# A change to a kernel

A Trainium2 kernel in Tile. Each change is traced through the code before it is run; then its result is given, and at the end why.

## The inputs

The reference program's inputs, by name, type and shape:

~~~text
x: float32 [4, 512, 288]
cond_1152: float32 [4, 288]
L0_cond_P: float32 [288, 64]
L0_cond_W: float32 [2016, 288]
L0_cond_b: float32 [2016]
L1_cond_W_qkv: float32 [288, 864]
L1_cond_b_qkv: float32 [864]
L1_cond_W_proj: float32 [288, 288]
L1_cond_b_proj: float32 [288]
L1_cond_W_fc1: float32 [288, 1152]
L1_cond_b_fc1: float32 [1152]
L1_cond_W_fc2: float32 [1152, 288]
L1_cond_b_fc2: float32 [288]
L1_cond_W_ada: float32 [288, 1728]
L1_cond_b_ada: float32 [1728]
L2_cond_w_qkv: float32 [288, 864]
L2_cond_b_qkv: float32 [864]
L2_cond_w_proj: float32 [288, 288]
L2_cond_b_proj: float32 [288]
L2_cond_qn_g: float32 [18]
L2_cond_qn_b: float32 [18]
L2_cond_kn_g: float32 [18]
L2_cond_kn_b: float32 [18]
L2_cond_w1: float32 [288, 1152]
L2_cond_b1: float32 [1152]
L2_cond_w2: float32 [1152, 288]
L2_cond_b2: float32 [288]
L2_cond_w_ada: float32 [288, 1728]
L2_cond_b_ada: float32 [1728]
L3_cond_w_adaln: float32 [288, 1728]
L3_cond_b_adaln: float32 [1728]
L3_cond_w_qkv: float32 [288, 864]
L3_cond_b_qkv: float32 [864]
L3_cond_w_proj: float32 [288, 288]
L3_cond_b_proj: float32 [288]
L3_cond_w_gate: float32 [288, 4]
L3_cond_w1: float32 [4, 288, 1152]
L3_cond_b1: float32 [4, 1152]
L3_cond_w2: float32 [4, 1152, 288]
L3_cond_b2: float32 [4, 288]
~~~

## The kernel

This version passes the check below. Parts that the changes do not touch are left out, as marked.

~~~python
import itertools
from contextlib import ExitStack
import concourse.bass as bass
import concourse.tile as tile
from concourse import mybir
from concourse._compat import with_exitstack
from concourse.masks import make_identity
F32 = mybir.dt.float32
U32 = mybir.dt.uint32
AF = mybir.ActivationFunctionType
ALU = mybir.AluOpType
AX = mybir.AxisListType
PSUM = bass.MemoryType.PSUM
B, T, C = 4, 512, 288
NT = 4
KC, KP = 3, 96
KW, TAIL, STRIPS = 2, 32, 3
H, HD, HS = 16, 18, 32
VS = HD + 1
NG = 4
HP = 7
QP = HP * HD
QK = 2 * C
NQ = -(-QK // QP)
NO = -(-C // QP)
LO = C - (NO - 1) * QP
FF = 1152
NF = FF // 128
NE = 4
D = 64
NSK = D * (D - 1) // 2
SQUARINGS = 16
ORDER = 10
# ... lines 34 to 39 stand in the diff
@with_exitstack
def cond_seq_kernel(ctx: ExitStack, tc: tile.TileContext, a: dict, out: bass.AP):
    nc = tc.nc
    pinned = [False]
    class InOrder:
        def __init__(self, engine):
            self.engine = engine
        def __getattr__(self, name):
            f = getattr(self.engine, name)
            def call(*args, **kw):
                ins = f(*args, **kw)
                return tc.keep_in_program_order(ins) if pinned[0] else ins
# ... lines 52 to 55 left out
    ctx.enter_context(nc.allow_non_contiguous_dma(reason="small vectors and padded heads"))
    const = ctx.enter_context(tc.tile_pool(name="const", bufs=1))
    wattn = ctx.enter_context(tc.tile_pool(name="wattn", bufs=2))
    wmlp = ctx.enter_context(tc.tile_pool(name="wmlp", bufs=1))
    work = ctx.enter_context(tc.tile_pool(name="work", bufs=2))
    mods = ctx.enter_context(tc.tile_pool(name="mods", bufs=1))
    ps = ctx.enter_context(tc.tile_pool(name="ps", bufs=2, space=PSUM))
    blocks = ctx.enter_context(ExitStack())
    fixed = blocks.enter_context(tc.tile_pool(name="fixed", bufs=1))
    def pmm(name):
        return ps.tile([128, 512], F32, tag="mm", name=name, bufs=3)
    def pbig(name):
        return ps.tile([128, 2, 512], F32, tag="big", name=name)
    def pacc(name):
# ... lines 70 to 78 stand in the diff
        xb = const.tile([128, NT, C], F32, name=f"x{b}")
        nc.scalar.dma_start(xb, a["x"][b].rearrange("(p j) c -> p j c", j=NT))
        x.append(xb)
    ident = const.tile([128, 128], F32, name="ident")
    make_identity(nc, ident)
    ones = const.tile([1, 128], F32, name="ones")
    nc.gpsimd.memset(ones, 1.0)
    eps6 = const.tile([128, 1], F32, name="eps6")
    nc.gpsimd.memset(eps6, 1e-6)
    eps5 = const.tile([128, 1], F32, name="eps5")
    nc.gpsimd.memset(eps5, 1e-5)
    varsel = const.tile([QP, HP, HD], F32, name="varsel")
    nc.gpsimd.memset(varsel, 1.0 / HD)
    for base, mult in ((0, 1), (HD - 1, -1)):
        nc.gpsimd.affine_select(
            out=varsel, in_=varsel, compare_op=ALU.is_ge, fill=0.0, base=base,
            pattern=[[-mult * HD, HP], [0, HD]], channel_multiplier=mult,
        )
    scol = const.tile([QP, NQ], F32, name="scol")
# ... lines 98 to 104 stand in the diff
        return KP + 1 if k == KC - 1 else KP
    def strip(i):
        return slice(i * TAIL, (i + 1) * TAIL)
    WA, WM = [], []
    def load(t, src):
        tc.keep_in_program_order(dma(t, src))
    def load_features(t, src):
        load(t[:, 0:KW, :], src[0:KW * 128].rearrange("(k p) n -> p k n", p=128))
        for i in range(STRIPS):
            load(t[strip(i), KW, :], src[KW * 128:])
    def load_attn(l, w_qkv, b_qkv, w_proj, b_proj):
# ... lines 116 to 120 left out
        brow = wattn.tile([1, QK], F32, tag="brow", name=f"brow{l}", bufs=1)
# ... lines 122 to 150 left out
    def projection_bias(l):
        wqk, wv, wp, brow, bv = WA[l]
        p = pmm(f"p_bv{l}")
        for m in range(NO):
            r = slice(0, QP if m < NO - 1 else LO)
            matmul(p[0:64, :C], bv[r, m, :], wp[r, m, :], start=(m == 0), stop=(m == NO - 1))
        vector.tensor_add(wp[0:64, NO - 1, :], wp[0:64, NO - 1, :], p[0:64, :C])
# ... lines 158 to 162 left out
    def load_mlp(l, w1, b1, w2, pool=None):
        w1, b1, w2 = (a[v] if isinstance(v, str) else v for v in (w1, b1, w2))
        pool = pool or wmlp
        t1 = pool.tile([128, KW + 1, FF], F32, tag="w1", name=f"w1_{l}")
        load_features(t1, w1)
        t4 = pool.tile([128, NF], F32, tag="b1", name=f"b1_{l}")
        load(t4, b1.rearrange("(f p) -> p f", p=128))
# ... lines 170 to 185 stand in the diff
        for t in M:
            nc.gpsimd.memset(t, 0.0)
        nc.gpsimd.memset(oc[0:64, NO - 1, :], 1.0)
        dma(one_row.rearrange("a (b t) -> (a b) t", t=T), oc[0:16, NO - 1, :])
        for i in range(2):
            for t in (Q[i], K[i]):
                t = t.rearrange("p g t -> p (g t)")
                scalar.activation(t, ident[:, 0:1].to_broadcast([128, NG * T]), AF.Copy, scale=0.0)
                yield
            if i == 0:
                dma(zero_row, Q[0][0:4].rearrange("p g t -> p (g t)"))
            dma(K[i].rearrange("(i r) g t -> i r (g t)", r=HS)[:, HD], one_row)
        for i in range(2):
            scalar.activation(VW[i].rearrange("p j n -> p (j n)"),
                              ident[:, 0:1].to_broadcast([128, NT * VW[i].shape[-1]]), AF.Copy, scale=0.0)
# ... lines 201 to 207 stand in the diff
    pt = pmm("p_sc")
    for k in range(KC):
        transpose(pt[:KP, k * B:(k + 1) * B], sc[:, k * KP:(k + 1) * KP], ident[:B, :B])
    nc.vector.tensor_copy(scT[0:KP].rearrange("p k b -> p (k b)"), pt[:KP, :KC * B])
    modT = []
    grow = const.tile([6 * B, C], F32, name="grow")
    gbias = const.tile([6 * B, C], F32, name="gbias")
# ... lines 215 to 220 left out
    def load_ada(n):
        w, bias = (("L1_cond_W_ada", "L1_cond_b_ada"), ("L2_cond_w_ada", "L2_cond_b_ada"),
                   ("L3_cond_w_adaln", "L3_cond_b_adaln"))[n // 2]
        wa = was[n] = borrow(n % 2, f"wa{n}", KP + 1, 3 * KC * C).rearrange("p (k n) -> p k n", k=KC)
# ... lines 225 to 227 left out
    def borrow(i, name, p, n):
        shape, tag = (([128, KW + 1, FF], "w1"), ([128, NF, C], "w2"))[i]
        t = wmlp.tile(shape, F32, tag=tag, name=name)
        return t.rearrange("p k n -> p (k n)")[0:p, 0:n]
# ... lines 232 to 268 left out
    def preload():
        tc.keep_in_program_order(nc.scalar.preload_act_table_set("natural_log_exp_and_others"))
# ... lines 271 to 280 left out
    with tc.tile_pool(name="l0", bufs=1) as l0, tc.tile_pool(name="l0w", bufs=2) as l0w, \
            tc.tile_pool(name="scratch", bufs=1, space=bass.MemoryType.DRAM) as scratch:
        X = l0.tile([D, 2 * D], F32, name="X")
# ... lines 284 to 328 left out
        def skew_and_exp():
# ... lines 330 to 384 left out
            S = l0.tile([128, 4, D], F32, name="S")
# ... lines 386 to 401 left out
            E = S
            for n in range(ORDER, 1, -1):
                p = products(f"p_ser{n}", S, E)
                E = l0w.tile([128, 4, D], F32, tag="E", name=f"ser{n}")
# ... lines 406 to 408 left out
            for n in range(SQUARINGS):
                p = products(f"p_sq{n}", E, E)
                E2 = l0w.tile([128, 4, D], F32, tag="E", name=f"sq{n}")
# ... lines 412 to 415 left out
                E = E2
# ... lines 417 to 455 left out
        pinned[0] = True
        main, fills, side = skew_and_exp(), clear(), itertools.chain(project_P(), first_modulations())
# ... lines 458 to 474 left out
        for _ in main:
            pass
        for _ in side:
# ... lines 478 to 480 left out
        norm, sign4 = dg[:, 0:1], dg[:, 1:2]
# ... lines 482 to 519 left out
    NB, LOOK = 3 * B, 10
    def normalize(l, part, b, after=None):
        xn = []
        mv = work.tile([128, NT, 2], F32, tag="mv", name=f"mv{l}_{part}_{b}")
        for j in range(NT):
            while after is not None and (after, j) not in done:
                yield False
            s6 = work.tile([128, 6], F32, tag="s6", name=f"s6_{l}_{part}_{b}_{j}", bufs=4)
            vector.bn_stats(s6, x[b][:, j, :])
            vector.bn_aggr(mv[:, j, :], s6)
            yield True
        r = work.tile([128, 2, NT], F32, tag="rstd", name=f"rstd{l}_{part}_{b}")
        y, t, var = r[:, 0, :], r[:, 1, :], mv[:, :, 1]
        scalar.activation(y, var, AF.Ln, bias=eps6)
        scalar.activation(y, y, AF.Exp, scale=-0.5)
        yield True
        vector.scalar_tensor_tensor(t, var, 1e-6, y, ALU.add, ALU.mult)
        vector.tensor_mul(t, t, y)
        vector.tensor_scalar(t, t, -0.5, 1.5, ALU.mult, ALU.add)
        vector.tensor_mul(y, y, t)
        yield True
        for j in range(NT):
            t = work.tile([128, C], F32, tag="xn", name=f"xn{l}_{part}_{b}_{j}", bufs=8)
            vector.tensor_scalar(t, x[b][:, j, :], mv[:, j, 0:1], y[:, j:j + 1], ALU.subtract, ALU.mult)
            xn.append(t)
            yield True
        XN[l, part, b] = xn
    XN, done = {}, set()
    def layernorm(l, part, b, dst, norm):
        for _ in norm:
            pass
        for _ in to_featT(dst, b, XN.pop((l, part, b)), modT[l][:, 2 * part + 1], modT[l][:, 2 * part], 2 + part):
# ... lines 552 to 566 left out
    def hidden(pool, tag, bufs, l, b, h, w1, b1, func, between=lambda: None):
        gs = []
        for f0 in range(0, NF, 3):
# ... lines 570 to 572 left out
            for i in range(3):
                for k in range(KW):
                    matmul(p[i], w1[:, k, cols[i]], h[:, k, :], start=(k == 0), stop=False)
            for i in range(3):
                matmul(p[i], w1[strip(i), KW, cols[i]], h[strip(i), KW, :], start=False, stop=True)
            for i in range(3):
                f = f0 + i
                if f % 2 == 0:
                    t = pool.tile([128, 2, T], F32, tag=tag, name=f"hid{l}_{b}_{f}", bufs=bufs)
                scalar.activation(t[:, f % 2, :], p[i], func, bias=b1[:, f:f + 1])
                gs.append(t[:, f % 2, :])
            if f0 == 0:
                between()
        return gs
    def mlp_out(l, b, j, gs, w2):
        p = pmm(f"p_y{l}_{b}_{j}")
# ... lines 589 to 598 stand in the diff
        w1 = a["L3_cond_w1"][e]
        if part == 0:
            for k in range(KW):
                load(t1[:, k], w1[k * 128:(k + 1) * 128])
            for i in range(128 // TAIL):
                load(t1[strip(i), KW], w1[KW * 128:])
        else:
            load(t2, a["L3_cond_w2"][e].rearrange("(f p) c -> p f c", p=128))
            load(t3, a["L3_cond_b1"][e].rearrange("(f p) -> p f", p=128))
            load(t4, row(a["L3_cond_b2"][e]).to_broadcast([128, C]))
    def wide(t, shape):
        return t.to_broadcast(shape)
    R = {}
    def prepare_routes():
        arena, at = borrow(0, "arena", 128, (KW + 1) * FF), [0]
        def tl(name, *dims):
            n = 1
            for d in dims:
                n *= d
            t = arena[:, at[0]:at[0] + n]
            at[0] += n
            names = [f"d{i}" for i in range(len(dims))]
            if len(dims) > 1:
                t = t.rearrange(f"p ({' '.join(names)}) -> p {' '.join(names)}", **{k: d for k, d in zip(names[1:], dims[1:])})
            R[name] = t
            return t
        def iota(t, base, pattern, mult):
            nc.gpsimd.iota(t, pattern=pattern, base=base, channel_multiplier=mult, allow_small_or_imprecise_dtypes=True)
        wg = tl("wg", KW + 1, NE)
        load(wg[:, 0:KW, :], a["L3_cond_w_gate"][0:KW * 128].rearrange("(k p) n -> p k n", p=128))
        load(wg[0:TAIL, KW, :], a["L3_cond_w_gate"][KW * 128:])
        iota(tl("iota128", 128), 0, [[1, 128]], 0)
        t = tl("before", 128)
        nc.gpsimd.memset(t, 1.0)
        nc.gpsimd.affine_select(out=t, in_=t, compare_op=ALU.is_gt, fill=0.0, base=0,
                                pattern=[[1, 128]], channel_multiplier=-1)
        nc.gpsimd.memset(tl("all1", 128), 1.0)
        iota(tl("back", B * NT), B * T - 1, [[-128, B * NT]], -1)
        iota(tl("token4", B, NT, NE), 0, [[T, B], [1, NT], [0, NE]], NT)
        steps = tl("steps", HI + 1)
        iota(steps, 0, [[128, HI + 1]], 0)
        lower = tl("lower", NE, NE)
# ... lines 641 to 650 stand in the diff
        iota(part, 0, [[0, 1]], 1)
        ge = tl("ge7", 7)
        fl = tl("fl", 2)
        vector.tensor_scalar(ge, steps[:, 1:8], 0.125, part, ALU.mult, ALU.is_le)
        vector.tensor_reduce(fl[:, 0:1], ge, AX.X, ALU.add)
        vector.tensor_reduce(fl[:, 1:2], ge[:, 1::2], AX.X, ALU.add)
        high, isw, isid, last, isid3, room = (tl(n, 1) for n in ("high", "isw", "isid", "last", "isid3", "room"))
        vector.scalar_tensor_tensor(high, fl[:, 0:1], -16.0, part, ALU.mult, ALU.add)
        vector.scalar_tensor_tensor(isw, fl[:, 1:2], -2.0, fl[:, 0:1], ALU.mult, ALU.add)
        vector.tensor_scalar(isid, isw, -1.0, 1.0, ALU.mult, ALU.add)
# ... lines 661 to 666 stand in the diff
                           ("rank", (NT, NE)), ("m", (NT, NE)), ("mx", (NT, 1)), ("pos", (NT * NE,)),
                           ("above", (NT * NE, HI + 1)), ("lo", (NT * NE,)), ("hw", (NT * NE, 2, HI))):
            tl(name, *dims)
        for b in range(B):
            load(xtab[b * T:(b + 1) * T, XW:], mrow[2, b:b + 1].to_broadcast([T, C]))
    def load_mods(b):
        for i in range(2):
            load(R["mods"][:, i], mrow[i, b:b + 1].to_broadcast([128, C]))
        nc.gpsimd.tensor_scalar_add(R["mods"][:, 1], R["mods"][:, 1], 1.0)
    def route(b):
        l, n16, h = 2, NT * NE, hT[1]
        xn = XN.pop((l, 1, b))
        shift, scale = R["mods"][:, 0], R["mods"][:, 1]
        for j in range(NT):
            vector.tensor_mul(xn[j], xn[j], scale)
            (nc.gpsimd if b < B - 1 else vector).tensor_add(xn[j], xn[j], shift)
            rows_j = xtab[b * T:(b + 1) * T].rearrange("(p j) c -> p j c", j=NT)[:, j]
# ... lines 684 to 699 stand in the diff
                r = slice(0, 128 if k < KW else TAIL)
                matmul(p[:, j * NE:(j + 1) * NE], h[r, k, j * 128:(j + 1) * 128], R["wg"][r, k, :],
                       start=(k == 0), stop=(k == KW))
            if j % 2:
                yield 1.6
        lg, rank, m, gt, ge, mx = (R[n] for n in ("lg", "rank", "m", "gt", "gte", "mx"))
        vector.tensor_copy(lg.rearrange("p j e -> p (j e)"), p[:, :n16])
        S4 = [128, NT, NE, NE]
        other, mine = wide(lg.rearrange("p j (o e) -> p j o e", o=1), S4), wide(lg.rearrange("p j (e o) -> p j e o", o=1), S4)
        vector.tensor_tensor(gt, other, mine, ALU.is_gt)
        vector.tensor_tensor(ge, other, mine, ALU.is_ge)
        vector.tensor_mul(ge, ge, wide(R["lower"].rearrange("p (o e) f -> p o e f", o=1), S4))
        yield 0.6
        vector.tensor_tensor(gt, gt, ge, ALU.max)
        vector.tensor_reduce(rank.rearrange("p j (e o) -> p j e o", o=1), gt, AX.X, ALU.add)
        vector.tensor_scalar(m, rank, 1.5, None, ALU.is_lt)
        count = R["count"]
# ... lines 717 to 723 stand in the diff
        pos, above, lo, hw, steps = (R[n] for n in ("pos", "above", "lo", "hw", "steps"))
        vector.scalar_tensor_tensor(pos.rearrange("p (j e) -> p j e", e=NE), rank, 1.5,
                                    wide(R["back"][:, b * NT:(b + 1) * NT].rearrange("p (j o) -> p j o", o=1), [128, NT, NE]),
# ... lines 727 to 734 stand in the diff
        vector.tensor_reduce(lo.rearrange("p (n o) -> p n o", o=1), above[:, :, 1:], AX.X, ALU.add)
        vector.scalar_tensor_tensor(lo, lo, -128.0, pos, ALU.mult, ALU.add)
        yield 0.6
        low = borrow(1, f"low{b}", 128, n16 * 128).rearrange("p (n k) -> p n k", k=128)
        for j in range(NT):
            q = slice(j * NE, (j + 1) * NE)
            vector.tensor_tensor(low[:, q], wide(lo[:, q].rearrange("p (n o) -> p n o", o=1), [128, NE, 128]),
                                 wide(R["iota128"].rearrange("p (o k) -> p o k", o=1), [128, NE, 128]), ALU.is_equal)
            yield 0.6
        vector.tensor_mul(lg, lg, m)
        vector.tensor_reduce(mx, lg, AX.X, ALU.add)
        vector.reciprocal(mx, mx)
        vector.tensor_mul(lg, lg, wide(mx, [128, NT, NE]))
        yield 0.6
        vector.tensor_sub(hw[:, :, 1], above[:, :, 0:HI], above[:, :, 1:])
# ... lines 750 to 756 stand in the diff
                q = j * NE + e
                matmul(p[e * 32:(e + 1) * 32, 0:128], hw[:, q].rearrange("p s k -> p (s k)"), low[:, q],
                       start=(j == 0), stop=(j == NT - 1))
        yield 2.0
        table = R["table"]
        if b:
            vector.tensor_add(table, table, p[:, 0:128])
# ... lines 764 to 811 stand in the diff
                r = at.tile([1, 2, HD], F32, tag="r18", name=f"r{name}")
                for s, w in enumerate(("L2_cond_q", "L2_cond_k")):
                    load(r[:, s, :], row(a[w + name]))
                nc.gpsimd.tensor_scalar_mul(r[:, 0, :], r[:, 0, :], SCALE)
                t = at.tile([128, 2, T], F32, tag="e", name=f"rr{name}", bufs=6)[0:1].rearrange("p s n -> p (s n)")[:, 0:QK]
                for s in range(2):
                    nc.gpsimd.tensor_copy(t[:, s * C:(s + 1) * C].rearrange("p (h d) -> p h d", d=HD),
                                          r[:, s:s + 1, :].to_broadcast([1, H, HD]))
                gains.append(to_columns(f"q{name}", t))
        def project(n, norm):
            l, b = divmod(n, B)
            wqk, wv = WA[l][:2]
            h = hT[0]
            yield from layernorm(l, 0, b, h, norm)
            qd = scratch.tile([2 * H, HD, T], F32, tag="qd", name=f"qd{n}")
# ... lines 827 to 858 left out
            for i in range(0, len(jobs), 2):
                pair = []
                for job, arg in jobs[i:i + 2]:
                    p, cost, operands, evict = job(arg)
# ... lines 863 to 888 left out
        def take_maxima(G):
            n, g = divmod(G, NG)
            p = pmm(f"p_m{G}")
            for j in range(NT):
                transpose(p[:, j * 128:(j + 1) * 128], M[G % 2][:, j].rearrange("p h r -> p (h r)"), ident)
            vector.tensor_sub(Q[n % 2][:, g, :], Q[n % 2][:, g, :], p)
        def weigh(G, step):
            n, g = divmod(G, NG)
            c, hp = step // 2, 1 - step % 2
            p = pbig(f"p_st{G}_{step}")
            for i in range(2):
                r = slice((2 * hp + i) * HS, (2 * hp + i + 1) * HS)
                matmul(p[:, i, :], K[n % 2][r, g, c * 128:(c + 1) * 128], Q[n % 2][r, g, :], start=True, stop=True)
            e = at.tile([128, 2, T], F32, tag="e", name=f"e{G}_{step}", bufs=6)
            scalar.activation(e, p, AF.Exp)
            return e
        def sum_values(G, po, c, es):
            n, g = divmod(G, NG)
            for h in range(4):
                v = (4 * g + h) * VS
                matmul(po[h * HS:(h + 1) * HS, :], VW[n % 2][:, c, v:v + HS], es[1 - h // 2][:, h % 2, :],
# ... lines 910 to 916 stand in the diff
                dma(oc[0:w, m, :], od.rearrange("h d t -> (h d) t")[m * QP:m * QP + w])
            yield
            vector.reciprocal(r, r)
            rd = scratch.tile([H, T], F32, tag="rd", name=f"rd{n}")
# ... lines 921 to 927 stand in the diff
            yield
            for m in range(NO):
                w = min(QP, C - m * QP)
                vector.tensor_mul(oc[0:w, m, :], oc[0:w, m, :], rb[0:w, m, :])
                yield
        def finish(n, inverse):
            l, b = divmod(n, B)
            for _ in inverse:
                pass
            gt = gate(l, 0, b)
            yield 0.5
            for j in range(NT):
                p = pmm(f"p_o{n}_{j}")
                for m in range(NO):
                    r = slice(0, QP if m < NO - 1 else LO + 1)
                    matmul(p[:, :C], oc[r, m, j * 128:(j + 1) * 128], WA[l][2][r, m, :],
                           start=(m == 0), stop=(m == NO - 1))
                add_gated(l, 0, b, j, p[:, :C], gt)
                done.add((n, j))
                yield 1.47
        def mlp(n):
            l, b = divmod(n, B)
            w1, w2, b1 = WM[l]
# ... lines 951 to 958 left out
        def attend(n, fill, total, norms):
            left = 0.0
            for step in range(8 * NG):
# ... lines 962 to 975 left out
                while left > 0:
                    cost = next(fill, "end")
# ... lines 978 to 986 left out
        def give_values():
# ... lines 988 to 994 left out
            if c == NT - 1:
# ... lines 996 to 998 left out
                if g == 0:
                    S[n] = (scratch.tile([H, T], F32, tag="sd", name=f"sd{n}"),
                            scratch.tile([H, HD, T], F32, tag="od", name=f"od{n}"))
# ... lines 1002 to 1004 left out
        def at_steps(gen, order):
            for c in order:
                if c == "I":
                    next(gen, None)
                yield c == "I"
        def first_ready(gens):
            while gens:
                for g in list(gens):
                    did = next(g, None)
# ... lines 1014 to 1018 left out
        def until_none(gen):
            for cost in gen:
                if cost is None:
                    return
                yield cost
        def routed(norm, b):
            load_mods(b)
# ... lines 1026 to 1032 stand in the diff
        norm = normalize(0, 0, 0)
        for _ in norm:
            pass
        norm1 = normalize(0, 0, 1)
        rest = rotate(1)
        sent = False
        for cost in project(0, norm):
            next(norm1, None)
            sent = sent or cost is None
            if sent and cost == 0.95:
                next(rest, None)
        norm = norm1
# ... lines 1045 to 1050 left out
        for n in range(NB):
            l, b = divmod(n, B)
            last = n and divmod(n - 1, B)
            fill, side, total = [], [], 0.0
# ... lines 1055 to 1060 left out
            if n + 1 < NB:
                new = project(n + 1, norm)
                fill.append(until_none(new))
                total += 15.3 + (4.5 if (n + 1) // B == 1 else 0.0)
            if n:
                inverse = invert(n - 1)
                side.append(at_steps(inverse, "..I..I.....III"))
                fill.append(finish(n - 1, inverse))
                total += 6.4
            if n + 1 < NB:
                fill.append(new)
                total += 5.7
            if n and last[0] < 2:
                norm2 = normalize(last[0], 1, last[1], n - 1)
                side.append(norm2)
                fill.append(layernorm(last[0], 1, last[1], hT[1], norm2))
# ... lines 1077 to 1087 stand in the diff
                projection_bias(0)
            if n + 2 < NB:
                norm = normalize((n + 2) // B, 0, (n + 2) % B)
                side.append(norm)
# ... lines 1092 to 1097 stand in the diff
                if l == 0:
                    head_norms()
            if n == 0:
                WM.append(load_mlp(0, "L1_cond_W_fc1", "L1_cond_b_fc1", "L1_cond_W_fc2"))
                nc.gpsimd.tensor_mul(gbias, gbias, grow)
            if 1 <= n <= 2 * B:
                mlp(n - 1)
# ... lines 1105 to 1139 stand in the diff
            for i in range(2):
                cols = slice(i * 128, (i + 1) * 128)
                for k in range(KW):
                    transpose(p[:, k * TS + i * 128:k * TS + (i + 1) * 128], XG[t, i][:, k * 128:(k + 1) * 128], ident)
# ... lines 1144 to 1158 stand in the diff
                cols = [slice((f0 + i) * 128, (f0 + i + 1) * 128) for i in range(3)]
                for i in range(3):
                    for k in range(KW):
                        matmul(p[i], w1[:, k, cols[i]], h[:, k, :], start=(k == 0), stop=False)
                for i in range(3):
                    matmul(p[i], w1[strip(i), KW, cols[i]], h[strip(i), KW, :], start=False, stop=True)
# ... lines 1165 to 1174 stand in the diff
                for f in range(NF):
                    matmul(p[:, :C], g[:, f, i * 128:(i + 1) * 128], w2[:, f, :], start=(f == 0), stop=(f == NF - 1))
                y = work.tile([128, C], F32, tag="gated", name=f"ye{t}_{i}", bufs=3)
                n = 2 * t + i
# ... lines 1179 to 1189 stand in the diff
        'L2_cond_w_qkv', 'L2_cond_b_qkv', 'L2_cond_w_proj', 'L2_cond_b_proj', 'L2_cond_qn_g', 'L2_cond_qn_b',
        'L2_cond_kn_g', 'L2_cond_kn_b', 'L2_cond_w1', 'L2_cond_b1', 'L2_cond_w2', 'L2_cond_b2', 'L2_cond_w_ada',
        'L2_cond_b_ada',
        'L3_cond_w_adaln', 'L3_cond_b_adaln', 'L3_cond_w_qkv', 'L3_cond_b_qkv', 'L3_cond_w_proj',
        'L3_cond_b_proj', 'L3_cond_w_gate', 'L3_cond_w1', 'L3_cond_b1', 'L3_cond_w2', 'L3_cond_b2']
_OUTS = [((4, 512, 288), 'float32')]
def kernel(**inputs):
# ... lines 1197 to 1208 left out
    for i, (shape, dtype) in enumerate(_OUTS):
        dt = _mybir.dt.from_np(_np.dtype(dtype))
        outs.append(nc.dram_tensor(f"out_{i}_dram", shape, dt, kind="ExternalOutput").ap())
# ... lines 1212 to 1215 left out
~~~

## The check

Each version is built for the chip and then run in the instruction-level simulator with its race detector on. The run must end, and the outputs must be finite and agree with the reference within bounds. A version can fail by a data race, a semaphore race, a deadlock, NaN or inf, wrong values, a read of memory that it has not written, or a refusal by the build. The simulator fills memory that was never written with NaN and refuses most reads of bytes that still belong to an earlier tile. Tile gives a tile its slot at its first write; tiles of one tag take their slots in the order in which the code first writes them, while other ready work may be reordered; a deadlock over slots is found when the kernel is built.

## Change 1, to the kernel above

~~~diff
--- before.py
+++ after.py
@@ -34,6 +34,7 @@
 SCALE = HD ** -0.5
 TS = 256
 TILES = (2 * B * T + NE * (TS - 1)) // TS
+EARLY = 5
 HI = B * T // 128
 XW = KW * 128 + STRIPS * TAIL
 DIAG = 1e-30
@@ -70,9 +71,10 @@
         return ps.tile([128, 512], F32, tag="acc", name=name, bufs=1)
     def row(v):
         return v.rearrange("(o n) -> o n", o=1)
-    P_in = const.tile([KP, KC, D], F32, name="P_in")
+    hT = [const.tile([128, KW + 1, T], F32, name=f"hT{i}") for i in range(2)]
+    P_in = hT[0][0:KP, KW, 0:KC * D].rearrange("p (k d) -> p k d", d=D)
     dma(P_in, a["L0_cond_P"].rearrange("(k p) d -> p k d", p=KP))
-    cond = const.tile([B, C], F32, name="cond")
+    cond, sc = hT[0][0:B, 0, 0:C], hT[0][0:B, 1, 0:C]
     nc.scalar.dma_start(cond, a["cond_1152"])
     x = []
     for b in range(B):
@@ -98,7 +100,6 @@
     nc.gpsimd.memset(scol, 1.0)
     nc.gpsimd.memset(scol[:, 0:C // QP], SCALE)
     nc.gpsimd.memset(scol[0:C % QP, C // QP:C // QP + 1], SCALE)
-    hT = [const.tile([128, KW + 1, T], F32, name=f"hT{i}") for i in range(2)]
     def two_rows(t, c0, c1, w):
         return bass.AP(tensor=t.tensor, offset=t.offset + c0, ap=[[c1 - c0, 2], [t.ap[0][0], t.shape[0]], [1, w]])
     def kk(k):
@@ -170,16 +171,21 @@
         t2 = pool.tile([128, NF, C], F32, tag="w2", name=f"w2_{l}")
         load(t2, w2.rearrange("(f p) n -> p f n", p=128))
         return t1, t2, t4
-    Q = [fixed.tile([128, NG, T], F32, name=f"Q{i}") for i in range(2)]
-    K = [fixed.tile([128, NG, T], F32, name=f"K{i}") for i in range(2)]
-    VW = [fixed.tile([128, NT, VS * H + HS - VS], F32, name=f"V{i}") for i in range(2)]
+    EW = (KW + 1) * FF + NF * C + NF + C
+    vw, mw = VS * H + HS - VS, 4 * HS
+    store = [fixed.tile([128, max(EW, 2 * NG * T + NT * (vw + i * 2 * mw))], F32, name=f"store{i}") for i in range(2)]
+    Q = [t[:, 0:NG * T].rearrange("p (g t) -> p g t", t=T) for t in store]
+    K = [t[:, NG * T:2 * NG * T].rearrange("p (g t) -> p g t", t=T) for t in store]
+    VW = [t[:, 2 * NG * T:2 * NG * T + NT * vw].rearrange("p (j n) -> p j n", n=vw) for t in store]
     V = [t[:, :, 0:VS * H].rearrange("p j (h r) -> p j h r", r=VS) for t in VW]
-    M = [fixed.tile([128, NT, 4, HS], F32, name=f"M{i}") for i in range(2)]
+    ms = 2 * NG * T + NT * vw
+    M = [store[1][:, ms + i * NT * mw:ms + (i + 1) * NT * mw].rearrange("p (j h r) -> p j h r", h=4, r=HS) for i in range(2)]
+    rb = fixed.tile([QP, NO, T], F32, name="rb")
     oc = fixed.tile([QP, NO, T], F32, name="oc")
     rows = ctx.enter_context(tc.tile_pool(name="rows", bufs=1, space=bass.MemoryType.DRAM))
     zero_row = rows.tile([4, NG * T], F32, name="zero_row")
     one_row = rows.tile([4, NG * T], F32, name="one_row")
-    etab = rows.tile([NE * 128, (KW + 1) * FF + NF * C + NF + C], F32, name="etab")
+    etab = rows.tile([NE * 128, EW], F32, name="etab")
     xtab = rows.tile([B * T, XW + C], F32, name="xtab")
     mrow = rows.tile([3, B, C], F32, name="mrow")
     def clear():
@@ -201,7 +207,6 @@
             for j in range(NT):
                 nc.gpsimd.memset(V[i][:, j, :, HD:VS], 1.0)
             yield
-    sc = const.tile([B, C], F32, name="sc")
     nc.scalar.activation(sc, cond, AF.Silu)
     scT = const.tile([KP + 1, KC, B], F32, name="scT")
     nc.gpsimd.memset(scT[KP:KP + 1, KC - 1, :], 1.0)
@@ -589,10 +594,14 @@
         for f in range(NF):
             matmul(p[:, :C], gs[f][:, j * 128:(j + 1) * 128], w2[:, f, :], start=(f == 0), stop=(f == NF - 1))
         return p[:, :C]
+    def gather(t, tab, i):
+        tc.keep_in_program_order(nc.gpsimd.indirect_dma_start(t, None, tab, bass.IndirectOffsetOnAxis(ap=i, axis=0)))
+    def gather_weights(t):
+        gather(store[t % 2][:, 0:EW], etab, widx[:, t:t + 1])
     def expert_tile(w):
         t1, t2, t3, t4 = 0, (KW + 1) * FF, (KW + 1) * FF + NF * C, (KW + 1) * FF + NF * C + NF
         return (w[:, t1:t2].rearrange("p (k n) -> p k n", n=FF), w[:, t2:t3].rearrange("p (f c) -> p f c", c=C),
-                w[:, t3:t4], w[:, t4:])
+                w[:, t3:t4], w[:, t4:t4 + C])
     def fill_table(part):
         e, part = divmod(part, 2)
         t1, t2, t3, t4 = expert_tile(etab[e * 128:(e + 1) * 128])
@@ -641,10 +650,10 @@
         nc.gpsimd.memset(lower, 0.0)
         for e in range(1, NE):
             nc.gpsimd.memset(lower[:, e, 0:e], 1.0)
-        own = tl("own", 2, NE)
+        own = tl("own", 3, NE)
         nc.gpsimd.memset(own, 0.0)
         for e in range(NE):
-            nc.gpsimd.memset(own[e * 32:(e + 1) * 32, 1, e:e + 1], 1.0)
+            nc.gpsimd.memset(own[e * 32:(e + 1) * 32, 1:3, e:e + 1], 1.0)
             if e:
                 nc.gpsimd.memset(own[e * 32:(e + 1) * 32, 0, 0:e], 1.0)
         part = tl("part", 1)
@@ -661,6 +670,7 @@
         vector.tensor_scalar(last, fl[:, 1:2], NE - 1.0, None, ALU.is_equal)
         vector.tensor_mul(isid3, isid, last)
         vector.scalar_tensor_tensor(room, last, -1000.0, high, ALU.mult, ALU.add)
+        tl("full", NE)
         nc.gpsimd.memset(tl("count", B * NT + 1, NE)[:, 0:1], 0.0)
         tl("table", 128)
         for name, dims in (("mods", (2, C)), ("gt", (NT, NE, NE)), ("gte", (NT, NE, NE)), ("lg", (NT, NE)),
@@ -684,16 +694,15 @@
             dma(rows_j[:, 0:C], xn[j])
             dma(rows_j[:, C:XW].rearrange("p (i t) -> p i t", t=TAIL),
                 wide(xn[j][:, C - TAIL:].rearrange("p (o t) -> p o t", o=1), [128, STRIPS - 1, TAIL]))
-            yield 0.6
+            yield 0.6 if j < NT - 1 else 1.2
         for k in range(KW + 1):
             p = pmm(f"p_r{b}_{k}")
             w = 128 if k < KW else TAIL
             for j in range(NT):
                 transpose(p[:w, j * 128:(j + 1) * 128], xn[j][:, k * 128:k * 128 + w], ident)
             scalar.copy(h[:w, k], p[:w])
-            yield 0.6
+            yield 0.8 if k < KW else 1.0
         load(out[b].rearrange("(p j) c -> p j c", j=NT), x[b])
-        yield 0.6
         p = pmm(f"p_logit{b}")
         for j in range(NT):
             for k in range(KW + 1):
@@ -717,7 +726,7 @@
         for j in range(NT):
             n = b * NT + j
             vector.tensor_add(count[:, n + 1], count[:, n], m[:, j])
-        yield 0.6
+        yield 1.2
         p = pmm(f"p_pos{b}")
         matmul(p[:, :n16], R["before"], m.rearrange("p j e -> p (j e)"), start=True, stop=False)
         matmul(p[:, :n16], R["all1"], count[:, b * NT:(b + 1) * NT].rearrange("p j e -> p (j e)"), start=False, stop=True)
@@ -727,8 +736,9 @@
                                     ALU.is_gt, ALU.mult)
         vector.tensor_reduce(mx, lg, AX.X, ALU.max)
         vector.tensor_sub(lg, lg, wide(mx, [128, NT, NE]))
+        preload()
         scalar.activation(lg, lg, AF.Exp)
-        yield 0.6
+        yield 1.0
         vector.tensor_add(pos, pos, p[:, :n16])
         vector.tensor_tensor(above, wide(pos.rearrange("p (n o) -> p n o", o=1), [128, n16, HI + 1]),
                              wide(steps.rearrange("p (o k) -> p o k", o=1), [128, n16, HI + 1]), ALU.is_ge)
@@ -750,7 +760,7 @@
         vector.tensor_mul(hw[:, :, 0], hw[:, :, 1],
                           wide(R["token4"][:, b].rearrange("p j (e o) -> p (j e) o", o=1), [128, n16, HI]))
         vector.tensor_mul(hw[:, :, 1], hw[:, :, 1], wide(lg.rearrange("p j (e o) -> p (j e) o", o=1), [128, n16, HI]))
-        yield 0.6
+        yield 1.2
         p = pmm(f"p_T{b}")
         for j in range(NT):
             for e in range(NE):
@@ -764,48 +774,75 @@
         else:
             vector.tensor_copy(table, p[:, 0:128])
         yield 0.3
-    def place(idx, wt, widx):
-        own, steps, iota128, lower = (R[n] for n in ("own", "steps", "iota128", "lower"))
-        def tl(shape, name):
-            return work.tile(shape, F32, tag="xn", name=name, bufs=8)
-        small = tl([128, C], "places")
-        tot, tiles, base, et = small[:, 0:4], small[:, 4:8], small[:, 8:12], small[:, 12:12 + TILES]
-        full = small[:, 32:60].rearrange("p (e k) -> p e k", e=NE)
-        two = small[:, 60:68].rearrange("p (s e) -> p s e", e=NE)
-        mine, t0, t1, t2 = (small[:, a:b] for a, b in ((68, 70), (70, 71), (71, 72), (72, 73)))
+    def place(late):
+        own, steps, iota128, lower, done = (R[n] for n in ("own", "steps", "iota128", "lower", "full"))
+        nt = TILES - EARLY if late else EARLY
+        ns = 2 * nt
+        small = work.tile([128, C], F32, tag="xn", name=f"places{late}", bufs=8)
+        tot, full, tiles, base = (small[:, i * NE:(i + 1) * NE] for i in range(4))
+        et, many = small[:, 16:16 + nt], small[:, 32:60].rearrange("p (e k) -> p e k", e=NE)
+        three, mine = small[:, 60:72].rearrange("p (s e) -> p s e", e=NE), small[:, 72:75]
+        t0, t1, t2 = (small[:, i:i + 1] for i in range(75, 78))
         low3 = small[:, 80:96].rearrange("p (e f) -> p e f", e=NE)
-        past = small[:, 96:96 + 3 * TILES].rearrange("p (t e) -> p t e", e=NE - 1)
-        p = pmm("p_tot")
-        matmul(p[:, :NE], R["all1"], R["count"][:, B * NT], start=True, stop=True)
+        past = small[:, 96:96 + 3 * nt].rearrange("p (t e) -> p t e", e=NE - 1)
+        p = pmm(f"p_tot{late}")
+        matmul(p[:, :NE], R["all1"], R["count"][:, (B if late else 2) * NT], start=True, stop=True)
+        yield 1.2
         vector.tensor_copy(tot, p[:, :NE])
-        vector.tensor_tensor(full, wide(tot.rearrange("p (e o) -> p e o", o=1), [128, NE, 7]),
-                             wide(steps[:, 2:16:2].rearrange("p (o k) -> p o k", o=1), [128, NE, 7]), ALU.is_gt)
-        vector.tensor_reduce(tiles.rearrange("p (e o) -> p e o", o=1), full, AX.X, ALU.add)
-        vector.tensor_scalar(tiles, tiles, 1.0, None, ALU.add)
-        vector.tensor_mul(two, own, wide(tiles.rearrange("p (o e) -> p o e", o=1), [128, 2, NE]))
-        vector.tensor_reduce(mine.rearrange("p (s o) -> p s o", o=1), two, AX.X, ALU.add)
-        vector.scalar_tensor_tensor(t0, mine[:, 0:1], 2.0, R["high"], ALU.mult, ALU.add)
-        vector.scalar_tensor_tensor(t1, mine[:, 1:2], 2.0, R["room"], ALU.mult, ALU.is_le)
+        vector.tensor_tensor(many, wide(tot.rearrange("p (e o) -> p e o", o=1), [128, NE, 7]),
+                             wide(steps[:, 2:16:2].rearrange("p (o k) -> p o k", o=1), [128, NE, 7]),
+                             ALU.is_gt if late else ALU.is_ge)
+        vector.tensor_reduce(full.rearrange("p (e o) -> p e o", o=1), many, AX.X, ALU.add)
+        if late:
+            vector.tensor_scalar(many[:, :, 0], tot, 0.0, None, ALU.is_gt)
+            vector.tensor_add(full, full, many[:, :, 0])
+            vector.tensor_sub(tiles, full, done)
+        else:
+            tiles = full
+        vector.tensor_mul(low3, lower, wide(tiles.rearrange("p (o e) -> p o e", o=1), [128, NE, NE]))
+        vector.tensor_reduce(base.rearrange("p (e o) -> p e o", o=1), low3, AX.X, ALU.add)
+        if not late:
+            vector.tensor_scalar(done, base, -1.0, float(EARLY), ALU.mult, ALU.add)
+            vector.tensor_scalar(done, done, 0.0, None, ALU.max)
+            vector.tensor_tensor(done, done, full, ALU.min)
+        vector.tensor_mul(three[:, 0], own[:, 0], tiles)
+        vector.tensor_mul(three[:, 2], own[:, 2], full)
+        if late:
+            vector.tensor_mul(three[:, 1], own[:, 1], done)
+        else:
+            vector.tensor_scalar(three[:, 1], own[:, 1], 0.0, None, ALU.mult)
+        vector.tensor_reduce(mine.rearrange("p (s o) -> p s o", o=1), three, AX.X, ALU.add)
+        yield 0.6
+        vector.tensor_sub(t0, mine[:, 0:1], mine[:, 1:2])
+        vector.scalar_tensor_tensor(t0, t0, 2.0, R["high"], ALU.mult, ALU.add)
+        vector.tensor_scalar(t2, t0, float(HI), None, ALU.add)
+        vector.scalar_tensor_tensor(t1, mine[:, 2:3], 2.0, R["room" if late else "high"], ALU.mult, ALU.is_le)
         vector.scalar_tensor_tensor(t0, t1, 1000.0, t0, ALU.mult, ALU.add)
-        vector.tensor_scalar(t2, t0, float(HI), None, ALU.add)
-        ns = 2 * TILES
-        sel = tl([128, C], "sel")[:, 0:3 * ns].rearrange("p (s n) -> p s n", n=ns)
+        vector.scalar_tensor_tensor(t1, mine[:, 1:2], 2.0, R["high"], ALU.mult, ALU.is_gt)
+        vector.scalar_tensor_tensor(t0, t1, 1000.0, t0, ALU.mult, ALU.add)
+        sel = work.tile([128, C], F32, tag="xn", name=f"sel{late}", bufs=8)[:, 0:3 * ns].rearrange("p (s n) -> p s n", n=ns)
         for i, (t, w) in enumerate(((t0, "isid"), (t0, "isw"), (t2, "isid3"))):
             vector.tensor_scalar(sel[:, i], iota128[:, 0:ns], t, R[w], ALU.is_equal, ALU.mult)
-        vector.tensor_add(sel[:, 0], sel[:, 0], sel[:, 2])
-        p = pmm("p_sel")
+        if late:
+            vector.tensor_add(sel[:, 0], sel[:, 0], sel[:, 2])
+        yield 1.2
+        p = pmm(f"p_sel{late}")
         matmul(p[:, 0:2 * ns], R["table"], sel[:, 0:2].rearrange("p s n -> p (s n)"), start=True, stop=True)
-        vector.tensor_scalar(idx, p[:, 0:ns], 0.25, None, ALU.add)
-        scalar.copy(wt, p[:, ns:2 * ns])
-        vector.tensor_mul(low3, lower, wide(tiles.rearrange("p (o e) -> p o e", o=1), [128, NE, NE]))
-        vector.tensor_reduce(base.rearrange("p (e o) -> p e o", o=1), low3, AX.X, ALU.add)
-        vector.tensor_tensor(past, wide(iota128[:, 0:TILES].rearrange("p (t o) -> p t o", o=1), [128, TILES, NE - 1]),
-                             wide(base[:, 1:].rearrange("p (o e) -> p o e", o=1), [128, TILES, NE - 1]), ALU.is_ge)
+        vector.tensor_tensor(past, wide(iota128[:, 0:nt].rearrange("p (t o) -> p t o", o=1), [128, nt, NE - 1]),
+                             wide(base[:, 1:].rearrange("p (o e) -> p o e", o=1), [128, nt, NE - 1]), ALU.is_ge)
         vector.tensor_reduce(et.rearrange("p (t o) -> p t o", o=1), past, AX.X, ALU.add)
         vector.tensor_scalar(et, et, 128.0, R["part"], ALU.mult, ALU.add)
-        vector.tensor_scalar(widx, et, 0.25, None, ALU.add)
-    with tc.tile_pool(name="attn", bufs=2) as at, \
-            tc.tile_pool(name="sums", bufs=2, space=bass.MemoryType.DRAM) as scratch:
+        t = EARLY if late else 0
+        vector.tensor_scalar(widx[:, t:t + nt], et, 0.25, None, ALU.add)
+        yield 1.2
+        vector.tensor_scalar(idx[:, 2 * t:2 * t + ns], p[:, 0:ns], 0.25, None, ALU.add)
+        scalar.copy(wt[:, 2 * t:2 * t + ns], p[:, ns:2 * ns])
+        yield 0.3
+    idx = const.tile([128, 2 * TILES], U32, name="idx")
+    wt = const.tile([128, 2 * TILES], F32, name="wt")
+    widx = const.tile([128, TILES], U32, name="widx")
+    scratch = ctx.enter_context(tc.tile_pool(name="sums", bufs=2, space=bass.MemoryType.DRAM))
+    with tc.tile_pool(name="attn", bufs=2) as at:
         gains = []
         def head_norms():
             for n, name in enumerate(("n_g", "n_b")):
@@ -910,7 +947,7 @@
                                  start=(c == 0), stop=(c == NT - 1))
         def invert(n):
             sd, od = S.pop(n)
-            r = at.tile([128, 64], F32, tag="sums", name=f"sums{n}")
+            r = fixed.tile([128, 64], F32, tag="sums", name=f"sums{n}")
             dma(r, sd.rearrange("h (q c) -> (h q) c", c=64))
             for m in range(NO):
                 w = min(QP, C - m * QP)
@@ -921,7 +958,6 @@
             dma(rd.rearrange("h (q c) -> (h q) c", c=64), r)
             rd2 = scratch.tile([H, HD, T], F32, tag="rd2", name=f"rd2{n}")
             dma(rd2, rd.rearrange("h (o t) -> h o t", o=1).to_broadcast([H, HD, T]))
-            rb = at.tile([QP, NO, T], F32, tag="rb", name=f"rb{n}", bufs=1)
             for m in range(NO):
                 w = min(QP, C - m * QP)
                 dma(rb[0:w, m, :], rd2.rearrange("h d t -> (h d) t")[m * QP:m * QP + w])
@@ -1026,7 +1062,7 @@
             for _ in norm:
                 pass
             yield from route(b)
-        E, ready, PO, S, there = [], [], [None], {}, set()
+        E, ready, PO, S, there, norms = [], [], [None], {}, set(), {}
         for _ in rotate(0):
             pass
         head_biases(0)
@@ -1077,11 +1113,15 @@
                 total += 1.8
             if n == NB - 3:
                 prepare_routes()
-            for r in {NB - 2: (0,), NB - 1: (1, 2)}.get(n, ()):
-                norm2 = normalize(2, 1, r, 2 * B + r)
-                side.append(norm2)
-                fill.append(routed(norm2, r))
+            for r in {NB - 2: (0, 1), NB - 1: (2,)}.get(n, ()):
+                norms[r] = normalize(2, 1, r, 2 * B + r)
+                side.append(norms[r])
+            if n == NB - 2:
+                fill.append(routed(norms[0], 0))
                 total += 18.0
+            if n == NB - 1:
+                fill = [routed(norms[1], 1), fill[0], place(0)]
+                total += 22.0
             if n == 0:
                 fill.append(modulations(range(2, 6)))
                 total += 7.2
@@ -1092,6 +1132,8 @@
             if 2 <= n < 2 + 2 * NE:
                 fill_table(n - 2)
             attend(n, itertools.chain(*fill), total, first_ready(side))
+            if n == NB - 1:
+                gather_weights(0)
             if n == 2 or n == B + 2:
                 projection_bias(l + 1)
                 head_biases(l + 1)
@@ -1105,35 +1147,41 @@
             if n == B:
                 WM.append(load_mlp(1, "L2_cond_w1", "L2_cond_b1", "L2_cond_w2"))
         give_values()
-        load_mods(B - 1)
-        norm = normalize(2, 1, B - 1, NB - 1)
-        for _ in finish(NB - 1, invert(NB - 1)):
-            next(norm, None)
-        for _ in norm:
-            pass
-        for _ in route(B - 1):
-            pass
-        pinned[0] = False
-    blocks.close()
+        last_inverse = invert(NB - 1)
+        next(last_inverse)
+        last_finish = finish(NB - 1, last_inverse)
     with tc.tile_pool(name="moe", bufs=1) as pool, tc.tile_pool(name="moe2", bufs=2) as pool2:
-        idx = pool.tile([128, 2 * TILES], U32, name="idx")
-        wt = pool.tile([128, 2 * TILES], F32, name="wt")
-        widx = pool.tile([128, TILES], U32, name="widx")
-        W = {0: pool2.tile([128, etab.shape[1]], F32, tag="W", name="W0")}
-        load(W[0], etab[0:128])
-        pinned[0] = True
-        place(idx, wt, widx)
         out_rows = out.rearrange("b t c -> (b t) c")
-        gather = lambda t, tab, i: tc.keep_in_program_order(nc.gpsimd.indirect_dma_start(
-            t, None, tab, bass.IndirectOffsetOnAxis(ap=i, axis=0)))
+        def slot(gen):
+            for cost in gen:
+                if cost >= 1.0:
+                    return True
+        def rest():
+            norm = normalize(2, 1, B - 1, NB - 1)
+            third = route(B - 2)
+            for c in "IBIBBIBBBBB":
+                if c == "I":
+                    next(last_inverse, None)
+                else:
+                    slot(third)
+                    yield
+            for _ in third:
+                pass
+            load_mods(B - 1)
+            while slot(last_finish):
+                next(norm, None)
+                yield
+            for _ in norm:
+                pass
+            yield
+            for gen in (route(B - 1), place(1)):
+                while slot(gen):
+                    yield
         XG, HT = {}, {}
         def gather_tokens(t):
             for h in range(2):
-                g = XG[t, h] = pool2.tile([128, XW + C], F32, tag="xg", name=f"xg{t}_{h}", bufs=6)
-                gather(g, xtab, idx[:, 2 * t + h:2 * t + h + 1])
-        def gather_weights(t):
-            W[t] = pool2.tile([128, etab.shape[1]], F32, tag="W", name=f"W{t}")
-            gather(W[t], etab, widx[:, t:t + 1])
+                g = XG[t, h] = pool2.tile([128, XW + C], F32, tag="xg", name=f"xg{t}_{h}", bufs=4)
+                gather(g, xtab if t >= EARLY else xtab[0:2 * T], idx[:, 2 * t + h:2 * t + h + 1])
         def tokens_T(t):
             h = HT[t] = pool2.tile([128, KW + 1, TS], F32, tag="hTe", name=f"hTe{t}")
             p, q = pmm(f"p_te{t}"), pmm(f"p_tf{t}")
@@ -1144,15 +1192,13 @@
                 transpose(q[:XW - KW * 128, cols], XG[t, i][:, KW * 128:XW], ident)
             vector.tensor_copy(h[:, 0:KW].rearrange("p k n -> p (k n)"), p)
             scalar.copy(h[:XW - KW * 128, KW], q[:XW - KW * 128, :TS])
-        gather_tokens(0)
-        gather_weights(1)
-        gather_tokens(1)
-        tokens_T(0)
-        for t in range(TILES):
-            w1, w2, b1, b2 = expert_tile(W.pop(t))
+        def tile_pieces(t):
+            w1, w2, b1, b2 = expert_tile(store[t % 2])
             h = HT.pop(t)
-            g = (borrow(0, f"hide{t}", 128, NF * TS).rearrange("p (f n) -> p f n", n=TS) if t % 2
-                 else pool.tile([128, NF, TS], F32, tag="hid", name=f"hide{t}"))
+            g = (borrow(1, f"hide{t}", 128, NF * TS) if t % 2 else
+                 pool.tile([128, NF * TS], F32, tag="hid", name=f"hide{t}")).rearrange("p (f n) -> p f n", n=TS)
+            if t + 1 < TILES:
+                gather_tokens(t + 1)
             for f0 in range(0, NF, 3):
                 p = pbig(f"p_he{t}_{f0}")
                 p = [p[:, 0, :TS], p[:, 1, :TS], pmm(f"p_he{t}_{f0 + 2}")[:, :TS]]
@@ -1165,10 +1211,10 @@
                 for i in range(3):
                     f = f0 + i
                     scalar.activation(g[:, f], p[i], AF.Gelu_apprx_tanh, bias=b1[:, f:f + 1])
+                yield
             if t + 1 < TILES:
                 tokens_T(t + 1)
-            if t + 2 < TILES:
-                gather_tokens(t + 2)
+                yield
             ys = []
             for i in range(2):
                 p = pmm(f"p_ye{t}_{i}")
@@ -1179,11 +1225,25 @@
                 vector.tensor_add(y, p[:, :C], b2)
                 vector.scalar_tensor_tensor(y, y, wt[:, n:n + 1], XG.pop((t, i))[:, XW:], ALU.mult, ALU.mult)
                 ys.append((y, n))
-            if t + 2 < TILES:
-                gather_weights(t + 2)
-            for y, n in ys:
-                tc.keep_in_program_order(nc.gpsimd.indirect_dma_start(
-                    out_rows, bass.IndirectOffsetOnAxis(ap=idx[:, n:n + 1], axis=0), y, None, compute_op=ALU.add))
+                if i:
+                    if t + 2 < TILES:
+                        if t + 2 == EARLY:
+                            for _ in others:
+                                pass
+                        gather_weights(t + 2)
+                    for y, n in ys:
+                        tc.keep_in_program_order(nc.gpsimd.indirect_dma_start(
+                            out_rows if t >= EARLY else out_rows[0:2 * T],
+                            bass.IndirectOffsetOnAxis(ap=idx[:, n:n + 1], axis=0), y, None, compute_op=ALU.add))
+                yield
+        others = rest()
+        gather_tokens(0)
+        gather_weights(1)
+        next(others)
+        tokens_T(0)
+        for t in range(TILES):
+            for _ in tile_pieces(t):
+                next(others, None)
 _INS = ['x', 'cond_1152', 'L0_cond_P', 'L0_cond_W', 'L0_cond_b',
         'L1_cond_W_qkv', 'L1_cond_b_qkv', 'L1_cond_W_proj', 'L1_cond_b_proj', 'L1_cond_W_fc1', 'L1_cond_b_fc1',
         'L1_cond_W_fc2', 'L1_cond_b_fc2', 'L1_cond_W_ada', 'L1_cond_b_ada',
~~~

### Trace

1. The hunks in order.
 - `EARLY = 5` is added.
 - `P_in`, `cond` and `sc` become views of `hT[0]`, which is allocated earlier.
 - Q, K, VW and M become views of two `store` tiles; `rb` moves to `fixed`; `etab` takes width `EW`.
 - `gather` and `gather_weights` are added, the latter into `store[t % 2]`.
 - `own` grows to three planes and `full` joins the arena.
 - `route` gets new yield costs and a `preload()`.
 - `place` is split into early and late halves; `idx`, `wt` and `widx` move to `const`; `scratch` moves to `ctx`.
 - `invert` takes `r` and `rb` from `fixed`.
 - The block loop keeps `norms`, routes batches 0 and 1 inside attention, and adds `place(0)`.
 - `blocks.close()` and `pinned[0] = False` go away.
 - The MoE phase becomes `tile_pieces` interleaved with `rest()`. Odd `hide` tiles move from `borrow(0)` to `borrow(1)`.

2. Views of `hT[0]`. `P_in` is plane 2, columns 0:192, partitions 0:96; `cond` and `sc` are planes 0 and 1, columns 0:288, partitions 0:4. They are disjoint, and each is written by its DMA or by the `Silu` before use. The first `project` writes `hT[0]` after the l0 block, in the same tile, so Tile orders it. This closes.

3. Store sizes. EW = 3·1152 + 9·288 + 9 + 288 = 6345. vw = 304 + 13 = 317 and mw = 128. `store[0]` has max(6345, 4096 + 1268 = 5364) = 6345 elements. `store[1]` has max(6345, 4096 + 4·573) = 6388; M starts at 5364 and ends at 5364 + 1024 = 6388, an exact fit. `t4:t4 + C` ends at 6345, so it stays inside the wider `store[1]`.

4. Space. In the attention phase the stores add 50932 − 47008 = 3924 bytes, `const` loses 3072 and gains about 416, and `sums` loses 256: about 1 KiB more. The tiles of `wattn`, `mods` and l0 are left out, so no total can be formed.

5. Is `EARLY = 5` always filled? Batches 0 and 1 make 2048 choices. The sum of floor(tot/256) over four experts is at least (2048 − 4·255)/256 = 4.02, hence 5. The late tiles number at most 19 − 5 = 14. Early indices come from a table holding only tokens 0..1023, matching `xtab[0:2 * T]` and `out_rows[0:2 * T]`.

6. Late placement. An expert's half k goes to 2(base − done) + k, with k < 2·done pushed out by 1000. `t2` is now taken before those additions, so the last expert's wrapped ids survive. Its reach is 2(base − done) + 31, where base − done is at least 8 − 5 = 3, beyond 27. The fields of `small` (16:30, 32:60, 60:72, 72:75, 75:78, 80:96, 96:138) do not overlap. `place` closes.

7. Third batch. `routed` does `load_mods(b)`, drains its norm and then runs `route`. Batch 2 now runs `third = route(B - 2)` directly. Does anything load its modulations? The printed calls are `routed(norms[0], 0)`, `routed(norms[1], 1)` and `load_mods(B - 1)`, the last after `third` is drained. So `route(2)` would multiply by batch 1's `R["mods"]`. `norms[2]` is only in `side`; whether it is exhausted before `XN.pop` depends on lines of `attend` that are left out. The modulations are a wrong-value fault if the kernel builds.

8. The slot of tag `w2`. `wmlp` has `bufs=1`. Two users now share it: `low = borrow(1, f"low{b}", ...)` in `route`, and `borrow(1, f"hide{t}", 128, NF * TS)` for odd t. Both fit (2048 and 2304 of 2592 elements). In which order are they first written and last read?

9. Calls of `others`. One `next(others)` comes before tile 0. A tile yields three times over `f0`, once after `tokens_T`, and twice in the `i` loop: six. Tile 0 makes calls 1–6, tile 1 calls 7–12, tile 2 calls 13–18, tile 3 calls 19–24.

10. Costs of at least 1.0 in `route`: 1.2 (rows), 1.0 (last transpose), 1.6, 1.6 (logits), 1.2 (count), 1.0 (exp), 1.2 (after `low` and `hw`), 2.0 (after `p_T`). That is eight slots; slot 7 writes `low`, slot 8 reads it in the `p_T` matmuls.

11. Batch 2. "IBIBBIBBBBB" has eight B, so calls 0–7 are slots 1–8. Call 6, at the end of tile 0, writes `low2`. Tile 1's first piece writes `hide1`, then call 7 emits `p_T2`. The `hide1` activation must wait for `p_T2`, which stands later on TensorE, but the matmuls before `p_T2` need nothing from that activation: they write two banks of a `big` tile and one of three `mm` slots. No cycle follows if program order is kept per engine.

12. Batch 3. Call 8 drains `third` and returns at the first 1.47 of `last_finish`; calls 9–11 take the other three; call 12 finds it ended, drains the norm and yields. Calls 13–18, over all of tile 2, are slots 1–6 of `route(3)`. Call 19 is slot 7.

13. Call 19 comes after the first piece of tile 3, which has already written `g[:, 0]` to `g[:, 2]` of `hide3`. Since tiles of one tag are first written in code order, `hide3` holds the only `w2` slot and `low3` must wait for its release. The last readers of `hide3` are `matmul(p[:, :C], g[:, f, i * 128:(i + 1) * 128], w2[:, f, :], ...)` in the fifth and sixth pieces of tile 3.

14. Call 20, after the second piece, emits slot 8: `matmul(p[e * 32:(e + 1) * 32, 0:128], hw[:, q]..., low[:, q], ...)`. This precedes tile 3's output matmuls. `pinned[0] = True` is set before the l0 work and its reset is removed, so wrapped instructions keep program order. The definition lines of `matmul` and `vector` are left out, but they are used as the wrapped forms beside `InOrder`. The Trainium skill also states that matmuls start and complete in program order.

15. The cycle. `p_T3` waits for the VectorE write of `low3`; that write waits for the slot of `hide3`; the slot waits for tile 3's output matmuls; those follow `p_T3` on TensorE. VectorE is blocked likewise: `tokens_T(4)` needs `vector.tensor_copy` behind the `low3` write. The drain at `t + 2 == EARLY` is in tile 3's last piece, too late to matter. The old code put odd `hide` tiles in `borrow(0)`, and all routing ended before the tiles began.

16. Remaining places. `gather_weights(0)` overwrites `store[0]` while block 11 uses the views of index 1, and `gather_weights(1)` follows `give_values`; Tile orders both. `invert` and `finish` use no tile of `at` after it closes. The `xg` tag needs at most two tiles' worth, four buffers, and the next gather comes after the previous tile's `XG.pop`.

17. Ranking. The slot cycle between `hide3` and `low3` follows from program order on every schedule and is met while the kernel is built. The missing modulations of batch 2 would show only in a run. A space refusal, or an undrained `norms[2]`, cannot be settled from the printed lines. The forecast is a deadlock over the single `w2` slot.

Verdict before the run: it deadlocks (chance of passing: 4 in 100).

### Result

The version deadlocked.

~~~text
DeadlockException: Deadlock detected!
Tile low3_11431 (needed by I-11432, InstTensorTensor from kernel.py::51) is waiting for a slot of tag 'w2' of pool 'wmlp' (bufs=1); all of that tag's slots are held by hide3_11404.
If the tiles on a line above must be live at the same time, raise bufs= for their tag or give some of them another tag.
  line 1272, in kernel: with _tile.TileContext(nc) as tc:
~~~

## Trying a fix

Steps 13 to 15 found it: `low3_11431`, first written by I-11432, waits for the one `w2` slot, which `hide3_11404` holds. Odd tiles below `EARLY` must leave that slot to routing; `hid` suits, needing no space. Step 7's missing `load_mods(B - 2)` is added too.

~~~diff
--- before.py
+++ after.py
@@ -1159,4 +1159,5 @@
         def rest():
             norm = normalize(2, 1, B - 1, NB - 1)
+            load_mods(B - 2)
             third = route(B - 2)
             for c in "IBIBBIBBBBB":
@@ -1196,5 +1197,5 @@
             w1, w2, b1, b2 = expert_tile(store[t % 2])
             h = HT.pop(t)
-            g = (borrow(1, f"hide{t}", 128, NF * TS) if t % 2 else
+            g = (borrow(1, f"hide{t}", 128, NF * TS) if t % 2 and t >= EARLY else
                  pool.tile([128, NF * TS], F32, tag="hid", name=f"hide{t}")).rearrange("p (f n) -> p f n", n=TS)
             if t + 1 < TILES:
~~~

Tiles 0 to 4 now share `hid`; each waits only for output matmuls of the tile before, earlier on TensorE. `others` is drained in tile 3, so `hide5` first takes `w2` after `low3` is read. `load_mods(B - 2)` follows batch 1's routing and precedes batch 2's. No tile grows. Remaining risks are a deadlock further on, such as over `xg`, `gated` or `mm`, and wrong values in the split placement, neither reached by a run yet. Chance of passing: 72 in 100.

The patched version passed the check.

The pass confirms that the cycle over `w2` is gone and no further deadlock lay behind it; the patched version was not run on a chip. The patch cures the fault and keeps the split. It gives up double-buffered `hide` in tiles 0 to 4; a second `hid` buffer would keep that for 9216 bytes, if they fit. "Each waits only for output matmuls of the tile before" is false for tile 0, which has no tile before it. "Odd tiles below `EARLY` must leave that slot to routing" is stricter than the fault: by step 11 `hide1` closes no cycle, so only `hide3` had to leave, though no run tried that. The patched version's pass does not test `load_mods(B - 2)` alone.

## Why change 1 failed

What decides is the check's slot rule: tiles of one tag are first written in code order, and a single slot passes on only after its holder's last read. The cycle does not need pinned matmuls: `p_T` and `p_ye` are both tiles of tag `mm`, so `p_T3` must be first written before the `p_ye` tiles of tile 3.

On a chip. The build stops while the instructions are being ordered, so no program exists and nothing reaches a chip.

The trace in hindsight. Steps 13 to 15 decided it. Recounted: six calls in each of tiles 0 to 3, eight B in the string, call 19 as slot 7, widths 2048 and 2304 within 2592. All hold.

Step 7, "a wrong-value fault if the kernel builds": the first build stopped too soon to show it, and the patched version adds the load together with the cure. The printed lines of the failing version show no `load_mods` for batch 2 before `route(B - 2)`, so the added line has a ground in the code, but the pass does not show that it was needed.

Step 14 rested on left-out wrapper definitions. `kernel.py::51` points into `InOrder`'s `call`, which settles the VectorE side only. Step 16 on `finish` rests on `gate` and `add_gated`, which are left out; the pass bears out its result. Step 11's reading of `low2` and `hide1` agrees with the message, which names neither.

To carry over. When two interleaved generators borrow one single-buffer tag, list by call number each tile's first write and last read. If a second tile's first write falls between them, check whether the first tile's last readers must come after anything that needs that write, through the order of an engine or through the slots of another tag.
